# A change to a kernel

A Trainium2 kernel in raw Bass. Each change is traced through the code before it is run; then its result is given, and at the end why.

## The inputs

From the reference program:

~~~python
kernel_name = 'mk_gnn_preln_d4_gnn_r8_c6f7a5'
~~~

The reference program's inputs, by name, type and shape:

~~~text
x: float32 [6250, 96]
src: int32 [200000]
dst: int32 [200000]
edge_attr_32: float32 [200000, 32]
L0_gnn_W_in: float32 [96, 96]
L0_gnn_b_in: float32 [96]
L0_gnn_gcn_W: float32 [3, 96, 96]
L0_gnn_gcn_b: float32 [3, 96]
L0_gnn_W_out: float32 [96, 96]
L0_gnn_b_out: float32 [96]
L1_gnn_W1: float32 [96, 96]
L1_gnn_b1: float32 [96]
L1_gnn_a1: float32 [1]
L1_gnn_W2: float32 [96, 96]
L1_gnn_b2: float32 [96]
L2_gnn_mW1: float32 [128, 96]
L2_gnn_mb1: float32 [96]
L2_gnn_mW2: float32 [96, 96]
L2_gnn_mb2: float32 [96]
L2_gnn_gW1: float32 [128, 96]
L2_gnn_gb1: float32 [96]
L2_gnn_gW2: float32 [96, 1]
L2_gnn_gb2: float32 [1]
L2_gnn_uW1: float32 [192, 96]
L2_gnn_ub1: float32 [96]
L2_gnn_uW2: float32 [96, 96]
L2_gnn_ub2: float32 [96]
L2_gnn_ln_g: float32 [96]
L2_gnn_ln_b: float32 [96]
L3_gnn_qW: float32 [96, 96]
L3_gnn_kW: float32 [96, 96]
L3_gnn_vW: float32 [96, 96]
~~~

## The kernel

This version passes the check below. Parts that the changes do not touch are left out, as marked.

~~~python
from contextlib import ExitStack
import numpy as np
import concourse.bass as bass
from concourse import mybir
F32 = mybir.dt.float32
BF16 = mybir.dt.bfloat16
F16 = mybir.dt.float16
I32 = mybir.dt.int32
ALU = mybir.AluOpType
ACT = mybir.ActivationFunctionType
AX_X = mybir.AxisListType.X
N = 6250
EDGES = 200000
D = 96
ED = 32
HEADS = 4
DH = D // HEADS
P = 128
TILES = -(-N // P)
NPAD = TILES * P
FULL = N // P
REST = N - FULL * P
GRP = 4
GROUPS = -(-TILES // GRP)
CH = P
U = 14
# ... lines 27 to 35 left out
BANKS = 7
assert U == 2 * BANKS
ROOM = 16
# ... lines 39 to 62 left out
assert PER // MARK == HOMES
# ... lines 64 to 66 left out
assert SUB * LAGS <= P
DEPTH = 4
assert QG * SETS == GRPS and QG <= P and E % ROW == 0
# ... lines 70 to 72 left out
BOUNDED = ("W_in_T", "gcn_T0", "gcn_T1", "gcn_T2", "W_out_T", "L1_gnn_W1", "L1_gnn_W2")
HEADS_TOP, HEADS_UNIT = 4.0, 64.0
assert D * HEADS_TOP * HEADS_UNIT < 32768.0
HALF = (TILES + 1) // 2
DEEP = 6
assert TILES % DEEP == 1 and DEEP % 2 == 0
GW = 3 * D
BIASES = ["L0_gnn_b_in", "L0_gnn_b_out", "L1_gnn_b1", "L1_gnn_b2", "L2_gnn_mb1", "L2_gnn_gb1", "L2_gnn_mb2",
          "L2_gnn_ub1", "L2_gnn_ub2", "L2_gnn_ln_g", "L2_gnn_ln_b"]
WEIGHTS = ["W_in_T", "gcn_T0", "gcn_T1", "gcn_T2", "W_out_T", "L1_gnn_W1", "L1_gnn_W2", "mW1_x", "gW1_x",
           "L2_gnn_mW2", "uW1_x", "uW1_a", "L2_gnn_uW2", "L3_gnn_qW", "L3_gnn_kW", "L3_gnn_vW"]
C_ID, C_TRI, C_IOTA = 0, P, 2 * P
# ... lines 85 to 88 left out
C_OPEN = C_BOUND + SETS
C_SPARE = C_OPEN + 1
C_W = C_SPARE + 1
ZERO_ROW = E + 1
# ... lines 93 to 98 stand in the diff
LAG = 3
SLOTS = 4
MT = 7
CHUNKS = TILES // MT
RING = 3
assert CHUNKS * MT == TILES
# ... lines 105 to 107 left out
assert MT - GRP <= GRP and (NPAD - (GROUPS - 1) * SB) * GRP <= SB
HIGH, LOW = float(np.exp(np.float32(10.0))), float(np.exp(np.float32(-10.0)))
def shape_constants():
    c = np.zeros((P, C_W), np.float32)
    c[:, C_ID:C_ID + P] = np.eye(P)
# ... lines 113 to 121 left out
def build(nc, x, src, dst, row_heads, src_rows, dst_rows, edge_t, consts, weights, bias, gcn_b, scalars, gate_w, mg_edge, qk_w, out):
# ... lines 123 to 138 left out
    with ExitStack() as ctx:
# ... lines 140 to 145 left out
        X = sb("X", [P, TILES, D])
        H = sb("H", [P, TILES, D])
        T = sb("T", [P, TILES, D])
        VA = sb("VA", [P, TILES * (D + AW)])
        V = VA[:, 0:TILES * D].rearrange("p (t f) -> p t f", t=TILES)
        AGG = VA[:, TILES * D:].rearrange("p (t f) -> p t f", t=TILES)
        KV = VA[:, 0:TILES * 2 * D].rearrange("p (t f) -> p t f", t=TILES)
        GA = sb("GA", [P, 2 * ROOM * (GW + 2 * D)])
        G = GA[:, 0:2 * U * GW].rearrange("p (h u f) -> p h u f", h=2, u=U)
        A = GA[:, 2 * U * GW:2 * U * (GW + 2 * D)].rearrange("p (h u f) -> p h u f", h=2, u=U)
# ... lines 156 to 161 stand in the diff
        di = [sb(f"di{h}", [CH, U], I32) for h in (0, 1)]
        ai = [sb(f"ai{h}", [CH, U], I32) for h in (0, 1)]
        flags = sb("flags", [CH, 4])
# ... lines 165 to 171 left out
        C = sb("C", [P, C_W])
# ... lines 173 to 175 left out
        B = sb("B", [P, len(BIASES) + 3, D])
# ... lines 177 to 186 left out
        st = sb("st", [P, 5, TILES])
# ... lines 188 to 195 left out
        a_flat = GA[:, 2 * U * GW:]
# ... lines 197 to 215 left out
        spread = ea_flat[:, 0:6 * TILES].rearrange("p (t k) -> p t k", k=6)
# ... lines 217 to 285 left out
        Vt = GA[:, NPAD:2 * NPAD].rearrange("p (t e f) -> p t e f", t=TILES, e=HEADS)
# ... lines 287 to 293 left out
        after = SLOTS * HEADS * SB
        ident_b = VA[:, after:after + P // 2].bitcast(F16)
# ... lines 296 to 346 left out
        scaled_ready = sem("scaled_ready")
# ... lines 348 to 353 left out
        stats_wanted = sem("stats_wanted")
        stats_ready = sem("stats_ready")
# ... lines 356 to 374 left out
        gelu_wanted = sem("gelu_wanted")
# ... lines 376 to 385 left out
        weighted = onehot_ready
# ... lines 387 to 393 left out
        rows_landed = [[sem(f"rows_landed{h}_{k}") for k in range(BANKS)] for h in (0, 1)]
        both_rows = [*rows_landed[0], *rows_landed[1]]
        scattered = [[both_rows[n * ACCS + a] if n * ACCS + a < 2 * BANKS else sem(f"scattered{n}_{a}")
# ... lines 397 to 401 left out
        values_cleared = sem("values_cleared")
# ... lines 403 to 405 left out
        nodes_free = sem("nodes_free")
# ... lines 407 to 423 left out
        def first(i):
# ... lines 425 to 429 left out
        def tiles(eng, body, n):
# ... lines 431 to 444 left out
        def passed(eng, s):
            eng.sem_inc(s, 1)
# ... lines 447 to 469 left out
        def tiles_of(b):
            return range(GRP * b, min(GRP * b + GRP, TILES))
# ... lines 472 to 485 left out
        def _(sp):
            def load(to, of):
                sp.dma_start(to, of).then_inc(inputs_landed, 16)
            sp.dma_start(heads_i, row_heads.unsqueeze(0).to_broadcast((QG, E // ROW))).then_inc(consts_landed, 16)
            sp.dma_start(C[:, :], consts).then_inc(consts_landed, 16)
# ... lines 491 to 495 left out
            sp.dma_start(X[:, 0:FULL, :], by_tile(x[0:FULL * P, :])).then_inc(nodes_in, 16)
            sp.dma_start(X[0:REST, FULL, :], x[FULL * P:N, :]).then_inc(nodes_in, 16)
# ... lines 498 to 514 left out
            def put_tables(k, *tables):
                for g in range(GROUPS):
                    sp.wait_ge(table_ready, (k - 1) * GROUPS + g + 1)
                    group = slice(GRP * g, min(GRP * g + GRP, TILES))
                    for to, of in tables:
                        sp.dma_start(by_tile(to)[:, group, :], of[:, group, :]).then_inc(table_stored, 16)
# ... lines 521 to 611 left out
            def masks(m):
# ... lines 613 to 615 left out
                elif m < RING:
                    sp.wait_ge(nodes_free, 2)
# ... lines 618 to 622 left out
            def put_out(k):
                sp.wait_ge(out_ready, k + 1)
                full = slice(GRP * k, min(GRP * k + GRP, FULL))
                if full.stop > full.start:
                    sp.dma_start(by_tile(out[0:FULL * P, :])[:, full, :], X[:, full, :]).then_inc(out_stored, 16)
            def attention():
                for b in range(GROUPS):
                    for c in range(CHUNKS):
                        masks(b * CHUNKS + c)
                        if c == 5 and b:
                            put_out(b - 1)
                put_out(GROUPS - 1)
                sp.dma_start(out[FULL * P:N, :], X[0:REST, FULL, :]).then_inc(out_stored, 16)
                sp.wait_ge(out_stored, 16 * GROUPS)
            def way(fast):
# ... lines 638 to 661 left out
                for k, piece in enumerate(pieces):
                    sp.wait_ge(out_ready, k + 1)
                    full = slice(piece.start, min(piece.stop, FULL))
                    sp.dma_start(by_tile(out[0:FULL * P, :])[:, full, :], X[:, full, :]).then_inc(out_stored, 16)
                sp.dma_start(out[FULL * P:N, :], X[0:REST, FULL, :]).then_inc(out_stored, 16)
# ... lines 667 to 670 left out
        def _(pool):
# ... lines 672 to 678 left out
            for k in range(SETS):
                gather(win_d[:, k, :], dst.unsqueeze(1), base_i[:, k:k + 1], dst_found)
            pool.wait_ge(finds_wanted, 3)
            for k in range(SETS):
                for j in range(SUBS):
                    n = k * SUBS + j
                    gather(win_s[:, k, j * P:(j + 1) * P], src.unsqueeze(1), runs_at[:, n:n + 1], sources_found)
            def add_biases():
                def add_bias(d):
# ... lines 688 to 691 left out
                    bias_row = B[:, len(BIASES):len(BIASES) + 1, :].to_broadcast([P, 2, D])
# ... lines 693 to 696 left out
            def sum_pass():
                pool.wait_ge(sources_landed, 16)
                pool.wait_ge(table_stored, 16 * GROUPS * 2)
                for k in range(2 * ITER):
                    for j in range(U):
                        if j % 2 == 0:
# ... lines 703 to 711 stand in the diff
                pool.wait_ge(nodes_landed, 32)
                for h in (0, 1):
                    pool.wait_ge(sums_stored[h], 16 * ITER)
# ... lines 715 to 717 left out
            def scatter_pass(n, stored):
                def gathers(h, i):
                    if not first(i):
# ... lines 721 to 746 left out
                with pool.Fori(1, ITER) as i:
                    gathers(0, i)
                    scatters(1, i + (-1))
                    gathers(1, i)
# ... lines 751 to 767 stand in the diff
                    op = pool.tensor_tensor(X[:, group, :], X[:, group, :], H[:, group, :], ALU.add)
                op.then_inc(nodes_free, 1)
                for n in range(len(STEPS_A)):
                    for pair in (0, 1):
                        e = slot[n % SLOTS][:, 2 * pair:2 * pair + 2, 0:cols_of(n)]
                        pool.wait_ge(exps_ready, 3 * n + 2 * pair + 1)
                        pool.tensor_scalar(e, e, HIGH, LOW, ALU.min, ALU.max).then_inc(clipped, 1)
            def way(fast):
                if fast:
                    add_biases()
                    sum_pass()
                    attention()
# ... lines 780 to 788 left out
        def _(pe):
            pe.wait_ge(inputs_landed, 16 * n_inputs)
            pe.wait_ge(consts_landed, 32)
            ident = C[:, C_ID:C_ID + P]
            at = {}
            def turn_limits(step):
# ... lines 795 to 800 left out
                else:
                    mm = pe.matmul(p_top[:, 2 * P:2 * P + 4], C[0:1, C_TRI:C_TRI + P], limits[0:1, 2:6], start=True,
# ... lines 803 to 949 left out
            def join_weights():
# ... lines 951 to 953 left out
                pe.transpose(p_tr[k % 2][0:D, P:2 * P], B[:, BIASES.index("L2_gnn_mb2"), :], ident).then_inc(turned, 1)
# ... lines 955 to 960 left out
            def update_nodes():
# ... lines 962 to 977 left out
                for g in range(GROUPS + 1):
                    if g < GROUPS:
                        pe.wait_ge(ends_landed[g], 16 * len(tiles_of(g)))
# ... lines 981 to 1016 left out
            def sum_pass():
                pe.wait_ge(hT_ready, at["turn"])
                pe.wait_ge(product_used, at["mm"])
                def edges(m):
# ... lines 1021 to 1023 left out
                    wait(pe, gelu_done, m - BANKS + 1)
# ... lines 1025 to 1041 left out
                pe.wait_ge(gelu_done, BANKS * BATCHES)
# ... lines 1043 to 1056 left out
            def dense_heads(h_in):
                assert at["stage"] + 1 == FAST_STAGES
                pe.wait_ge(weights_landed, 16)
                def turn(g):
                    k = at["turn"] + g
                    pe.wait_ge(nodes_ready, FAST_STAGES + g)
                    wait(pe, hT_ready, k - 1)
                    for t in tiles_of(g):
                        o = (t - GRP * g) * P
                        mm = pe.transpose(p_tr[k % 2][0:D, o:o + P], h_in[:, t, 0:D], ident)
                    mm.then_inc(turned, 1)
                turn(0)
                for g in range(GROUPS):
                    if g + 1 < GROUPS:
                        turn(g + 1)
                    k = at["turn"] + g
                    pe.wait_ge(hT_ready, k + 1)
                    wait(pe, q_ready, g - 1)
                    wait(pe, k_ready, g - 1)
                    for c in (0, 1):
                        mm = pe.matmul(p_e[2 * (g % 2) + c][:, 0:across(g)], Wqk[:, c, :], hT[:, k % 2, 0:across(g)],
                                       start=True, stop=True)
                    mm.then_inc(turned_ready, 1)
                    wait(pe, product_used, at["mm"] - 1)
                    for t in tiles_of(g):
                        o = t - GRP * g
                        mm = pe.matmul(p_mm[at["mm"] % 2][:, o * D:(o + 1) * D], hT[:, k % 2, o * P:(o + 1) * P],
                                       W[:, WEIGHTS.index("L3_gnn_vW"), :], start=True, stop=True)
                    mm.then_inc(product, 1)
                    at["mm"] += 1
                at["turn"] += GROUPS
            def attention():
# ... lines 1089 to 1145 left out
                pe.wait_ge(values_cleared, 3)
# ... lines 1147 to 1157 left out
            def way(fast):
# ... lines 1159 to 1168 left out
                for n in range(3):
                    if n:
                        dense(H, [f"gcn_T{n}"], by_group=fast and n == 1, scaled=fast)
# ... lines 1172 to 1174 left out
                dense(H, ["W_out_T"])
                dense(H, ["L1_gnn_W1"], by_group=True)
                convolution(3)
                dense(H, ["L1_gnn_W2"], scaled=fast)
                convolution(4)
                dense(H, ["mW1_x", "gW1_x"], by_group=True)
                if fast:
                    join_weights()
                dense(H, ["uW1_x"])
                if fast:
                    sum_pass()
                else:
                    scatter_pass(GATE)
                    dense(AGG, ["L2_gnn_mW2"])
                    dense(V, ["uW1_a"])
                if not fast:
                    dense(T, ["L2_gnn_uW2"])
                if fast:
                    dense_heads(H)
                    attention()
                else:
                    dense(H, ["L3_gnn_qW", "L3_gnn_kW", "L3_gnn_vW"], by_group=True)
                    scatter_pass(ATTEND)
            both_ways(pe, way)
# ... lines 1199 to 1208 stand in the diff
                    op = act.activation(H[:, t, :], X[:, t, :], ACT.Square, bias=st[:, 3, t:t + 1],
                                        accum_out=st[:, 0, t:t + 1])
                op.then_inc(stats_ready, 1)
                at.update(root=1)
                root()
            def first_layer():
                act.wait_ge(stats_wanted, 3)
                def scaled(g):
                    for t in tiles_of(g):
                        op = act.activation(H[:, t, :], X[:, t, :], ACT.Relu, bias=st[:, 4, t:t + 1],
                                            scale=st[:, 2, t:t + 1])
                        if t == 0:
                            op.then_inc(stats_ready, 1)
# ... lines 1222 to 1224 left out
                for g in range(GROUPS):
# ... lines 1226 to 1233 left out
                    act.activation(hT_all[:, g * SB:g * SB + across(g)], p_mm[g % 2][0:D, 0:across(g)], ACT.Relu,
                                   bias=b_in[:, 0:1]).then_inc(product_used, 1)
            def first_part(g, mm, n):
                act.wait_ge(product_used, mm + max(g, 1) + 1)
                group = slice(GRP * g, min(GRP * g + GRP, TILES))
                act.activation(parts[:, group, 0, :], T[:, group, :], ACT.Identity, scale=scales[:, n, 0:1]
# ... lines 1240 to 1265 left out
            def move_counts():
# ... lines 1267 to 1282 left out
                def spread(d, b):
# ... lines 1284 to 1291 left out
                def take_sums(d, b):
# ... lines 1293 to 1296 left out
                    act.activation(terms[:, b, :, :].rearrange("p k f -> p (k f)"), p_tr[b][:, 0:PARTS * D],
                                   ACT.Identity, scale=dinv_s[:, bass.ds(d, 1)]).then_inc(conv_used, 1)
# ... lines 1299 to 1326 left out
            def update_nodes():
                before = at["turn"], at["mm"]
                def keep(width, cols):
                    k = at["turn"]
                    act.wait_ge(turned, k + 1)
                    if k - before[0] >= 2:
                        act.wait_ge(product, before[1] + k - before[0] - 1)
                    act.activation(hT_sums[0:width, k % 2, 0:cols], p_tr[k % 2][0:width, 0:cols], ACT.Copy
                                   ).then_inc(hT_ready, 1)
                    at["turn"] += 1
                for g in range(GROUPS + 1):
                    if g < GROUPS:
                        keep(MW, across(g))
                    if g:
                        keep(D, across(g - 1))
                    if g < GROUPS:
                        at["mm"] += 1
                        group = slice(GRP * g, GRP * g + len(tiles_of(g)))
                        act.wait_ge(product_used, at["mm"])
# ... lines 1346 to 1351 stand in the diff
                for g in range(GROUPS):
                    for t in tiles_of(g):
                        op = act.activation(H[:, t, :], V[:, t, :], ACT.Identity, bias=st[:, 4, t:t + 1],
                                            scale=st[:, 2, t:t + 1])
                        if t == 0:
                            op.then_inc(stats_ready, 1)
                    op.then_inc(scaled_ready, 1)
            def gate(n, to):
                act.wait_ge(logit_ready, n + 1)
                act.activation(to, small[:, 0, 0:U], ACT.Sigmoid, bias=sc[0:CH, 1:2]).then_inc(gate_ready, 1)
            def sum_pass():
                def gate_of(n):
                    act.wait_ge(logit_ready, n + 1)
                    act.activation(gates, small[:, 0, 0:U], ACT.Tanh, bias=half_bias, scale=0.5).then_inc(gate_ready, 1)
                for n in range(BATCHES):
                    h = n % 2
                    wait(act, sums_ready[h], n // 2)
                    for k in range(BANKS):
                        act.wait_ge(hidden_ready, BANKS * n + k + 1)
# ... lines 1371 to 1376 left out
            def scatter_pass(n):
                base = n * 2 * ITER
                def body(i):
                    for h in (0, 1):
# ... lines 1381 to 1392 left out
                            cp = act.activation(R[:, h, 4 * k:4 * k + n_u, 0:width(n)],
                                                p_c[k][0:CH, :].rearrange("p (u f) -> p u f", u=4)[:, 0:n_u, 0:width(n)],
                                                ACT.Copy)
# ... lines 1396 to 1402 stand in the diff
                        act.wait_ge(product, at["mm"] + g - 1)
# ... lines 1404 to 1414 stand in the diff
                    cols = cols_of(n)
                    e = slot[n % SLOTS][:, :, 0:cols]
                    act.wait_ge(scores_ready, 2 * n + 1)
                    wait(act, summed, n - SLOTS + 1)
                    act.activation(e[:, 0:2, :], p_pair[:, :, 0:cols], ACT.Exp, scale=HEADS_UNIT ** -2).then_inc(exps_ready, 1)
                    act.wait_ge(scores_ready, 2 * n + 2)
                    act.activation(e[:, 2, :], p_e[2][:, 0:cols], ACT.Exp, scale=HEADS_UNIT ** -2).then_inc(exps_ready, 1)
                    if b and n == FIRST_A[b] + LAG:
                        keep_heads(b - 1, n)
                    act.activation(e[:, 3, :], p_last[n % 2][:, 0:cols], ACT.Exp, scale=HEADS_UNIT ** -2).then_inc(exps_ready, 1)
                    if b and n == FIRST_A[b] + LAG - 1:
                        move_heads(b - 1)
                move_heads(GROUPS - 1)
                keep_heads(GROUPS - 1, len(STEPS_A) + LAG)
# ... lines 1429 to 1438 left out
            def way(fast):
                at.update(turn=GROUPS, mm=GROUPS, root=stats_first)
# ... lines 1441 to 1445 left out
                root()
# ... lines 1447 to 1452 left out
                root()
# ... lines 1454 to 1457 left out
                root()
# ... lines 1459 to 1465 left out
                else:
                    scatter_pass(GATE)
                    dense()
                    dense()
# ... lines 1470 to 1482 stand in the diff
        @block.vector
        def _(dve):
            at = {}
            nodes = [P, TILES, D]
            agg = AGG[:, :, 0:D]
            def per_node(ap):
                return ap.unsqueeze(2).to_broadcast(nodes)
            def bias_index(name):
                return BIASES.index(name) if name in BIASES else len(BIASES) + int(name)
            def per_feature(name):
                return B[:, bias_index(name), :].unsqueeze(1).to_broadcast(nodes)
            dve.memset(key_d[:, 0:LAGS], -1).then_inc(keys_cleared, 1)
            dve.memset(key_d[:, LAGS + STEPS:wide], 1 << 30).then_inc(keys_cleared, 1)
            dve.memset(X[:, FULL, :], 0.0).then_inc(bd_cleared, 1)
# ... lines 1497 to 1516 left out
            dve.tensor_reduce(st[:, 3, :], X[:, :, :], AX_X, ALU.add)
            dve.drain()
            dve.tensor_scalar(st[:, 3, :], st[:, 3, :], -1.0 / D, None, ALU.mult).then_inc(stats_wanted, 1)
# ... lines 1520 to 1547 left out
            def rsqrt(plus, times=None):
                at["root"] += 1
                if times is None:
                    dve.tensor_scalar(st[:, 0, :], st[:, 0, :], plus, None, ALU.add).then_inc(stats_wanted, 1)
                else:
                    dve.tensor_scalar(st[:, 0, :], st[:, 0, :], times, plus, ALU.mult, ALU.add).then_inc(stats_wanted, 1)
                dve.drain()
                dve.wait_ge(stats_ready, at["root"])
# ... lines 1556 to 1565 left out
            def invert_spread():
                dve.wait_ge(stats_ready, 1)
# ... lines 1568 to 1571 left out
                dve.tensor_tensor(st[:, 4, :], st[:, 3, :], st[:, 2, :], ALU.mult).then_inc(stats_wanted, 1)
# ... lines 1573 to 1621 left out
            def bound_weights(step):
                inner = limits[0:1, 0:1]
                if step == 0:
                    first = WEIGHTS.index(BOUNDED[0])
# ... lines 1626 to 1665 left out
            def prepare_lists(s):
# ... lines 1667 to 1677 left out
                dve.sem_inc(lists_ready, 1)
            def mark_pairs():
# ... lines 1680 to 1707 left out
                dve.sem_inc(conv_used, 1)
                dve.sem_inc(terms_added, 2)
# ... lines 1710 to 1731 left out
            def degrees():
# ... lines 1733 to 1741 left out
                def onehots(i):
                    for h in (0, 1):
# ... lines 1744 to 1749 left out
                        dve.tensor_tensor(hi_bits[h][:, :, 0:TILES],
                                          dst_hi[:, at_batch(i, h)].unsqueeze(2).to_broadcast([CH, U, TILES]),
                                          C[0:CH, C_IOTA:C_IOTA + TILES].unsqueeze(1).to_broadcast([CH, U, TILES]),
# ... lines 1753 to 1759 left out
                dve.tensor_copy(st[:, 4, :], p_e[2][:, 0:TILES])
                dve.memset(st[:, 0, :], 1.0)
                dve.drain()
                dve.tensor_tensor_scan(st[:, 3, :], st[:, 0, :], st[:, 4, :], 0.0, ALU.mult, ALU.add)
                dve.drain()
                dve.tensor_tensor(st[:, 3, :], st[:, 3, :], st[:, 4, :], ALU.subtract)
                dve.drain()
                dve.tensor_tensor(st[:, 3, :], st[:, 3, :], p_e[1][:, 0:TILES], ALU.add)
                dve.drain()
                dve.tensor_scalar(ends[:, :], st[:, 3, :], -1.0, 0.0, ALU.add, ALU.max)
                dve.drain()
            def measure(of, one):
                dve.bn_stats(out=spread[:, one, :].rearrange("p o k -> p (o k)"),
                             in_=of[:, one, :].rearrange("p o f -> p (o f)"))
            def measure_group(of, g):
                dve.drain()
                for t in tiles_of(g):
                    measure(of, slice(t, t + 1))
            def invert_spreads():
                evens, odds = spread[:, :, 1], spread[:, :, 4]
                dve.drain()
                dve.tensor_tensor(st[:, 3, :], evens, odds, ALU.add)
                dve.tensor_tensor(st[:, 2, :], evens, odds, ALU.subtract)
                dve.tensor_tensor(st[:, 0, :], spread[:, :, 2], spread[:, :, 5], ALU.add)
                dve.drain()
                dve.tensor_scalar(st[:, 3, :], st[:, 3, :], 0.5, None, ALU.mult)
                dve.tensor_tensor(st[:, 2, :], st[:, 2, :], st[:, 2, :], ALU.mult)
                dve.drain()
                dve.scalar_tensor_tensor(out=st[:, 0, :], in0=st[:, 2, :], scalar=D / 4.0, in1=st[:, 0, :], op0=ALU.mult,
# ... lines 1789 to 1794 stand in the diff
                                           ALU.mult)
                op.then_inc(nodes_ready, 1)
            def norm_group(g):
                group = slice(GRP * g, GRP * g + len(tiles_of(g)))
                def pair(k):
                    return st[:, k, group].unsqueeze(2).to_broadcast([P, len(tiles_of(g)), D])
                dve.tensor_tensor(H[:, group, :], X[:, group, :], pair(3), ALU.subtract)
                dve.drain()
                dve.scalar_tensor_tensor(out=H[:, group, :], in0=H[:, group, :], scalar=0.0, in1=pair(2), op0=ALU.max,
                                         op1=ALU.mult).then_inc(nodes_ready, 1)
            def split_group(g, n):
                group = slice(GRP * g, min(GRP * g + GRP, TILES))
                dve.wait_ge(cast_ready, n * GROUPS + g + 1)
                dve.scalar_tensor_tensor(out=parts[:, group, 1, :], in0=T[:, group, :], scalar=scales[:, n, 0:1],
                                         in1=parts[:, group, 0, :], op0=ALU.mult, op1=ALU.subtract).then_inc(parts_ready, 1)
# ... lines 1810 to 1824 left out
            def dense(tos, ready=False, biases=None, factor=None, base=None, table=False,
                      split=None, listed=False, ahead=None, behind=None):
                if ready:
                    dve.sem_inc(nodes_ready, 1)
                if ahead:
                    for g in range(AHEAD):
                        ahead(g)
                for g in range(GROUPS):
                    for tiles_in in bank_tiles(g, len(tos)):
                        dve.wait_ge(product, at["mm"] + 1)
                        n_t = len(tiles_in)
                        group = slice(tiles_in.start, tiles_in.stop)
# ... lines 1837 to 1853 left out
                    if table:
                        dve.drain()
                        dve.sem_inc(table_ready, 1)
# ... lines 1857 to 1876 left out
            def finish_tile(one, held, used, finish):
                sums = tile_sums
                dve.scalar_tensor_tensor(out=sums, in0=held[:, 0:D].unsqueeze(1), scalar=dinv_s[:, one], in1=T[:, one, :],
                                         op0=ALU.mult, op1=ALU.add)
                dve.drain()
                dve.scalar_tensor_tensor(out=sums, in0=held[:, D:2 * D].unsqueeze(1), scalar=dinv_s[:, one], in1=sums,
# ... lines 1883 to 1886 left out
            def adjacency(n, bias_name, finish):
                m = n - 1
                if m == 0:
                    add_feature(X[:, :, :], "L0_gnn_b_out")
                def tile(d, b, r):
# ... lines 1892 to 1895 left out
                    if n in (1, 3):
                        dve.tensor_reduce(tops[:, bass.ds(d, 1)], H[:, bass.ds(d, 1), :], AX_X, ALU.max,
# ... lines 1898 to 1910 left out
            def gated(n, hid, row, gate):
                dve.tensor_tensor(M[:, :, 0:D], hid[:, :, D:2 * D],
                                  row.unsqueeze(1).to_broadcast([CH, U, D]), ALU.mult)
                dve.drain()
                dve.tensor_reduce(small[:, 0, 0:U], M[:, :, 0:D], AX_X, ALU.add).then_inc(logit_ready, 1)
                dve.wait_ge(gate_ready, n + 1)
                dve.tensor_tensor(M[:, :, 0:D], hid[:, :, 0:D], gate.unsqueeze(2).to_broadcast([CH, U, D]), ALU.mult)
                return dve.tensor_copy(M[:, :, D:MW], gate.unsqueeze(2))
            def sum_pass():
                dve.tensor_copy(gate_row, gw2[0:CH, :])
                dve.tensor_scalar(half_bias, sc[0:CH, 1:2], 0.5, None, ALU.mult)
                dve.drain()
                for n in range(BATCHES):
                    h = n % 2
                    dve.drain()
                    dve.wait_ge(gelu_done, BANKS * (n + 1))
                    hid = A[0:CH, h, :, :]
                    dve.tensor_tensor(M[:, :, 0:D], hid[:, :, D:2 * D], gate_row.unsqueeze(1).to_broadcast([CH, U, D]),
# ... lines 1929 to 1932 left out
                    dve.scalar_tensor_tensor(out=M[:, :, 0:D], in0=gates.unsqueeze(2).to_broadcast([CH, U, D]), scalar=1.0,
                                             in1=hid[:, :, 0:D], op0=ALU.add, op1=ALU.mult)
                    dve.tensor_scalar(M[:, :, D:MW], gates.unsqueeze(2), 1.0, None, ALU.add)
                    for j in range(U):
# ... lines 1937 to 1943 left out
                        op = dve.scalar_tensor_tensor(out=R[:, h, j, 0:MW], in0=before, scalar=keep[:, step:step + 1],
                                                      in1=M[:, j, 0:MW], op0=ALU.mult, op1=ALU.add)
                    op.then_inc(sums_ready[h], 1)
                for g in range(GROUPS + 1):
                    if g < GROUPS:
                        n_t = len(tiles_of(g))
# ... lines 1950 to 1954 left out
                    if g:
                        n_t = len(tiles_of(g - 1))
                        group = slice(GRP * (g - 1), GRP * (g - 1) + n_t)
                        dve.wait_ge(product, at["mm"] + 1)
                        dve.tensor_tensor(V[:, group, :], p_mm[at["mm"] % 2][:, 0:n_t * D].rearrange(
# ... lines 1960 to 1965 stand in the diff
                dve.wait_ge(lists_landed[h], (i + (n * ITER + 1)) * 32)
                dve.wait_ge(krow_landed[h], i * 16 + (n * ITER * 16 + 16))
                if not first(i):
                    dve.wait_ge(comb_ready, i * 2 + (h - 1 + n * 2 * ITER))
                wait_scattered(dve, n, i, h)
                dve.tensor_tensor(same[h], krow[:, h, :, :], key[:, :].unsqueeze(2).to_broadcast([CH, U, CH]),
                                  ALU.is_equal)
                dve.drain()
                dve.tensor_tensor(stmp, same[h],
                                  C[0:CH, C_BEFORE:C_BEFORE + CH].unsqueeze(1).to_broadcast([CH, U, CH]), ALU.mult)
                dve.drain()
                dve.tensor_reduce(small[:, 2, 0:U], stmp, AX_X, ALU.max)
                dve.tensor_scalar(small[:, 3, 0:U], key[:, :], C[0:CH, C_TRASH:C_TRASH + 1], -1.0, ALU.subtract,
# ... lines 1979 to 1983 left out
            def attend(i, h):
# ... lines 1985 to 1993 left out
                return dve.tensor_tensor(M[:, :, 0:D].rearrange("p u (e f) -> p u e f", e=HEADS),
                                         v.rearrange("p u (e f) -> p u e f", e=HEADS),
                                         M[:, :, D:AW].unsqueeze(3).to_broadcast([CH, U, HEADS, DH]), ALU.mult)
            def finish_attention(piece):
# ... lines 1998 to 2000 left out
                dve.reciprocal(weights_sum, weights_sum)
                dve.drain()
                for e in range(HEADS):
                    part = AGG[:, piece, e * DH:(e + 1) * DH]
                    dve.tensor_tensor(part, part, AGG[:, piece, D + e:D + e + 1].to_broadcast(
                        [P, piece.stop - piece.start, DH]), ALU.mult)
                dve.drain()
                dve.tensor_tensor(X[:, piece, :], X[:, piece, :], AGG[:, piece, 0:D], ALU.add).then_inc(out_ready, 1)
            def scatter_pass(n):
                dve.wait_ge(table_stored, 16 * GROUPS * (n + 1 if n < CONVS else CONVS + 2 if n == GATE else CONVS + 4))
                def body(i):
                    for h in (0, 1):
# ... lines 2013 to 2024 left out
                        dve.sem_inc(msg_ready, 1)
                        dve.sem_inc(gathered_used[h], 1)
                turns(dve, body)
                for k, piece in enumerate(pieces):
                    dve.wait_ge(acc_landed[k], 16 * ACCS * (n + 1))
                    cols = slice(piece.start * AW, piece.stop * AW)
# ... lines 2031 to 2034 left out
                        finish_attention(piece)
                if n < ATTEND:
                    dve.memset(g_flat, 0.0).then_inc(zeros_wanted, 1)
# ... lines 2038 to 2044 stand in the diff
                    for k, (to, ready) in enumerate(((qT[g][:, :, 0:across(g)], q_ready), (kT[:, :, nodes], k_ready))):
                        dve.wait_ge(firsts_ready, 2 * g + k + 1)
                        dve.scalar_tensor_tensor(out=to[:, 1, :], in0=p_e[2 * (g % 2) + k][:, 0:across(g)],
                                                 scalar=HEADS_UNIT, in1=to[:, 0, :], op0=ALU.mult,
                                                 op1=ALU.subtract).then_inc(ready, 1)
                    dve.wait_ge(product, at["mm"] + 1)
                    dve.tensor_copy(Vt[:, GRP * g:GRP * g + n_t, :, 0:DH],
# ... lines 2052 to 2059 stand in the diff
                sums = heads_t[:, 0:n_t * P].rearrange("p (t e f) -> p t e f", t=n_t, e=HEADS)
                of = X[:, GRP * b:GRP * b + n_t, :]
                dve.drain()
                if part == 0:
                    dve.wait_ge(heads_used, b + 1)
                    dve.tensor_scalar(rec[:, 0:n_t, :], sums[:, :, :, DH], 1e-8, None, ALU.add)
                if part == 1:
                    dve.reciprocal(rec[:, 0:n_t, :], rec[:, 0:n_t, :])
                if part == 2:
                    dve.tensor_tensor(done_t[:, 0:n_t, :].rearrange("p t (e f) -> p t e f", e=HEADS), sums[:, :, :, 0:DH],
                                      rec[:, 0:n_t, :].unsqueeze(3).to_broadcast([P, n_t, HEADS, DH]), ALU.mult)
                if part == 3:
                    dve.tensor_tensor(of, of, done_t[:, 0:n_t, :], ALU.add).then_inc(out_ready, 1)
            def attention():
                for n, (b, ds) in enumerate(STEPS_A):
                    dve.wait_ge(mask_ready, n + 1)
                    for pair in (0, 1):
                        e = slot[n % SLOTS][:, 2 * pair:2 * pair + 2, 0:cols_of(n)]
                        dve.wait_ge(clipped, 2 * n + pair + 1)
                        dve.tensor_tensor(e, e, p_mm[n % 2][:, 0:cols_of(n)].unsqueeze(1).to_broadcast(
                            [P, 2, cols_of(n)]), ALU.mult).then_inc(weighed, 1)
                    if b and LAG <= n - FIRST_A[b] < LAG + 4:
                        finish_heads(b - 1, n - FIRST_A[b] - LAG)
                for part in range(4):
                    finish_heads(GROUPS - 1, part)
            def way(fast):
                at.update(mm=GROUPS, root=stats_first, table=0)
# ... lines 2087 to 2119 left out
                for n in range(3):
                    convolution(n, str(n), relu_step)
                    if not fast or n:
                        dve.drain()
                        dve.sem_inc(nodes_ready, 1)
                dense([X], base=X, behind=lambda g: measure_group(X, g))
                invert_spreads()
                def prelu(of, tmp):
                    dve.tensor_scalar(tmp[:, of, :], sums_of(of), 0.0, sc[:, 0:1], ALU.min, ALU.mult)
                    dve.drain()
                    dve.scalar_tensor_tensor(out=H[:, of, :], in0=sums_of(of), scalar=0.0, in1=tmp[:, of, :],
# ... lines 2131 to 2133 left out
                dve.sem_inc(nodes_ready, 1)
                def to_x(of, tmp):
                    dve.tensor_tensor(X[:, of, :], X[:, of, :], sums_of(of), ALU.add)
                    dve.drain()
                    for one in [of] if fast else [slice(t, t + 1) for t in range(TILES)]:
                        measure(X, one)
                convolution(4, "L1_gnn_b2", to_x)
                if fast:
                    dve.sem_inc(nodes_settled, 1)
                invert_spreads()
                dense([T, V], biases=["L2_gnn_mb1", "L2_gnn_gb1"], table=True, ahead=norm_group)
# ... lines 2145 to 2152 left out
                add_feature(H[:, :, :], "L2_gnn_ub2")
                add_feature(X[:, :, :], "L2_gnn_ln_b")
                dve.drain()
                if fast:
                    sum_pass()
                    dve.sem_inc(gelu_wanted, 1)
                else:
                    scatter_pass(GATE)
                    dve.sem_inc(nodes_ready, 1)
                    gates_bias = a_flat[:, 0:TILES * D].rearrange("p (t f) -> p t f", t=TILES)
                    dve.tensor_tensor(gates_bias, per_node(AGG[:, :, D:MW].rearrange("p t f -> p (t f)")),
                                      per_feature("L2_gnn_mb2"), ALU.mult)
                    dve.drain()
                    dense([V], base=gates_bias)
                    dense([T], ready=True, base=T)
# ... lines 2168 to 2194 stand in the diff
            both_ways(dve, way)
def kernel(**inputs):
    import concourse.bacc as _bacc
    from concourse.bass_utils import run_bass_kernel_spmd as _run
# ... lines 2199 to 2208 left out
    arrays = {
# ... lines 2210 to 2215 left out
        "bias": np.stack([a[k] for k in BIASES]),
# ... lines 2217 to 2220 left out
        "qk_w": np.stack([np.pad(a[k].reshape(D, HEADS, DH), ((0, 0), (0, 0), (0, HW - DH))).reshape(D, P)
# ... lines 2222 to 2233 left out
~~~

## The check

Each version is built for the chip and then run in the instruction-level simulator with its race detector on. The run must end, and the outputs must be finite and agree with the reference within bounds. A version can fail by a data race, a semaphore race, a deadlock, NaN or inf, wrong values, a read of memory that it has not written, or a refusal by the build. The simulator fills memory that was never written with NaN and refuses most reads of bytes that still belong to an earlier tile. The race detector takes semaphore waits and drains, with what follows from them, as order. Queue order serves between TensorE's matmuls and transposes, except in the row-tile case below; on another engine it does not order a compute instruction's write after an earlier compute instruction's read, whatever the distance. It also counts as data races, when nothing orders them, two engines on one PSUM bank and 32-partition quadrant, reads included; two matmuls from different row tiles of one tiling mode into one bank and quadrant; and two Pool instructions in which different Q7 cores both read or both write the same 16 partitions, the cores being counted from each operand's start partition. A wait on an engine's compute instruction covers its earlier compute instructions. Most reads of SBUF or PSUM bytes last written under another tensor's name are refused, padding included.

## Change 1, to the kernel above

~~~diff
--- before.py
+++ after.py
@@ -93,6 +93,13 @@
 CONVS = 5
 GATE, ATTEND = CONVS, CONVS + 1
 AHEAD = 3
+EARLY = 5
+ROOT_AT = EARLY + 1
+LATE_ROOT = 3
+SCALE_AT = EARLY + 3
+SUM_AT = EARLY + 5
+LATE_SUMS = {0: (6, 7, 8), 1: (9, 10), 2: (11, 12)}
+assert SCALE_AT + EARLY <= GROUPS
 FAST_STAGES = 4 + 4 * GROUPS + 1
 HW = 32
 SB = GRP * P
@@ -156,6 +163,7 @@
         R = sb("R", [CH, 2, U, AW])
         Mr = sb("M", [CH, ROOM, AW])
         M = Mr[:, 0:U, :]
+        early, late = range(0, EARLY), range(EARLY, GROUPS)
         EA = sb("EA", [P, 2, UG, CH])
         keep = sb("keep", [CH, STEPS])
         si = [sb(f"si{h}", [CH, U], I32) for h in (0, 1)]
@@ -703,9 +711,6 @@
                             wait(pool, hidden_ready, BANKS * (k - 2) + j // 2 + 1)
                         gather(G[0:CH, k % 2, j, 0:2 * D], table_mg, sources[:, U * k + j:U * k + j + 1],
                                rows_landed[k % 2][j // 2])
-                        if j % 2:
-                            m = 2 * U * (GW + 2 * D) + BANKS * k + j // 2
-                            pool.memset(GA[:, m:m + 1], 0.0)
                 pool.wait_ge(sums_ready[1], ITER)
                 pool.indirect_dma_start(out=run_m, out_offset=bass.IndirectOffsetOnAxis(ap=open_at[:, 0:1], axis=0),
                                         in_=R[:, 1, U - 1, :], in_offset=None, compute_op=ALU.add).then_inc(open_added, 16)
@@ -751,17 +756,17 @@
                     scatters(0, i)
                 scatters(1, ITER - 1)
             def attention():
-                pool.wait_ge(gelu_wanted, 1)
-                pool.memset(Vt[:, :, :, DH + 1:], 0.0).then_inc(values_cleared, 1)
-                pool.tensor_copy(ident_b, C[:, C_ID:C_ID + P]).then_inc(values_cleared, 1)
-                pool.drain()
-                pool.memset(Vt[:, :, :, DH:DH + 1], 1.0).then_inc(values_cleared, 1)
                 for g in range(GROUPS):
                     n_t = len(tiles_of(g))
                     group = slice(GRP * g, GRP * g + n_t)
                     pool.wait_ge(scaled_ready, g + 1)
                     pool.tensor_tensor(H[:, group, :], H[:, group, :], B[:, BIASES.index("L2_gnn_ln_g"), :].unsqueeze(1)
                                        .to_broadcast([P, n_t, D]), ALU.mult).then_inc(weighted, 1)
+                pool.wait_ge(gelu_wanted, 1)
+                pool.memset(Vt[:, :, :, DH + 1:], 0.0).then_inc(values_cleared, 1)
+                pool.tensor_copy(ident_b, C[:, C_ID:C_ID + P]).then_inc(values_cleared, 1)
+                pool.drain()
+                pool.memset(Vt[:, :, :, DH:DH + 1], 1.0).then_inc(values_cleared, 1)
                 for g in range(GROUPS):
                     group = slice(GRP * g, GRP * g + len(tiles_of(g)))
                     pool.wait_ge(nodes_ready, FAST_STAGES + g)
@@ -1199,10 +1204,11 @@
         @block.scalar
         def _(act):
             at = {}
-            def root():
+            def root(tiles=range(GROUPS)):
+                s = slice(GRP * tiles.start, min(GRP * tiles.stop, TILES))
                 at["root"] += 1
                 act.wait_ge(stats_wanted, at["root"])
-                act.activation(st[:, 1, :], st[:, 0, :], ACT.Sqrt).then_inc(stats_ready, 1)
+                act.activation(st[:, 1, s], st[:, 0, s], ACT.Sqrt).then_inc(stats_ready, 1)
             def norm_nodes():
                 act.wait_ge(stats_wanted, 1)
                 for t in range(TILES):
@@ -1346,6 +1352,20 @@
                         act.activation(T[:, group, :], T[:, group, :], ACT.Gelu).then_inc(gelu_nodes, 1)
                     if g:
                         at["mm"] += 1
+                    if g == ROOT_AT:
+                        root(early)
+                    if SCALE_AT <= g < SCALE_AT + EARLY:
+                        scale_group(g - SCALE_AT, first=g == SCALE_AT)
+            def scale_group(g, first):
+                if first:
+                    at["root"] += 1
+                    act.wait_ge(stats_wanted, at["root"])
+                for t in tiles_of(g):
+                    op = act.activation(H[:, t, :], V[:, t, :], ACT.Identity, bias=st[:, 4, t:t + 1],
+                                        scale=st[:, 2, t:t + 1])
+                    if first and t == GRP * g:
+                        op.then_inc(stats_ready, 1)
+                op.then_inc(scaled_ready, 1)
             def scale_nodes():
                 at["root"] += 1
                 act.wait_ge(stats_wanted, at["root"])
@@ -1396,7 +1416,7 @@
                         cp.then_inc(comb_ready, 1)
                 turns(act, body)
             def dense_heads():
-                for g in range(GROUPS):
+                def keep(g):
                     k = at["turn"]
                     act.wait_ge(turned, k + 1)
                     if g >= 2:
@@ -1404,11 +1424,21 @@
                     act.activation(hT[:, k % 2, 0:across(g)], p_tr[k % 2][0:D, 0:across(g)], ACT.Copy
                                    ).then_inc(hT_ready, 1)
                     at["turn"] += 1
+                for g in range(EARLY, EARLY + 3):
+                    scale_group(g, first=g == EARLY)
+                keep(0)
+                for g in range(GROUPS):
+                    if g + 1 < GROUPS:
+                        keep(g + 1)
                     act.wait_ge(turned_ready, g + 1)
                     act.activation(qT[g][:, 0, 0:across(g)], p_e[2 * (g % 2)][:, 0:across(g)], ACT.Identity,
                                    scale=HEADS_UNIT).then_inc(firsts_ready, 1)
                     act.activation(kT[:, 0, g * SB:g * SB + across(g)], p_e[2 * (g % 2) + 1][:, 0:across(g)], ACT.Identity,
                                    scale=HEADS_UNIT).then_inc(firsts_ready, 1)
+                    for n in range(EARLY + 3 + 2 * g, min(EARLY + 5 + 2 * g, GROUPS)):
+                        scale_group(n, first=False)
+                    if g == LATE_ROOT:
+                        root(late)
                 at["mm"] += GROUPS
             def attention():
                 for n, (b, ds) in enumerate(STEPS_A):
@@ -1470,13 +1500,15 @@
                     act.wait_ge(gelu_wanted, 1)
                     act.activation(T[:, :, :], T[:, :, :], ACT.Gelu).then_inc(gelu_nodes, 1)
                     dense()
-                root()
-                scale_nodes()
-                root()
                 if fast:
+                    root(late)
+                    root(early)
                     dense_heads()
                     attention()
                 else:
+                    root()
+                    scale_nodes()
+                    root()
                     dense(3)
                     scatter_pass(ATTEND)
             both_ways(act, way)
@@ -1789,6 +1821,46 @@
                                          op1=ALU.add)
                 dve.drain()
                 rsqrt(1e-5, 1.0 / D)
+            def ask_spread(tiles):
+                s = slice(GRP * tiles.start, min(GRP * tiles.stop, TILES))
+                evens, odds = spread[:, s, 1], spread[:, s, 4]
+                dve.drain()
+                dve.tensor_tensor(st[:, 3, s], evens, odds, ALU.add)
+                dve.tensor_tensor(st[:, 2, s], evens, odds, ALU.subtract)
+                dve.tensor_tensor(st[:, 0, s], spread[:, s, 2], spread[:, s, 5], ALU.add)
+                dve.drain()
+                dve.tensor_scalar(st[:, 3, s], st[:, 3, s], 0.5, None, ALU.mult)
+                dve.tensor_tensor(st[:, 2, s], st[:, 2, s], st[:, 2, s], ALU.mult)
+                dve.drain()
+                dve.scalar_tensor_tensor(out=st[:, 0, s], in0=st[:, 2, s], scalar=D / 4.0, in1=st[:, 0, s], op0=ALU.mult,
+                                         op1=ALU.add)
+                dve.drain()
+                at["root"] += 1
+                dve.tensor_scalar(st[:, 0, s], st[:, 0, s], 1.0 / D, 1e-5, ALU.mult, ALU.add).then_inc(stats_wanted, 1)
+                return at["root"]
+            def take_spread(tiles, asked):
+                s = slice(GRP * tiles.start, min(GRP * tiles.stop, TILES))
+                dve.wait_ge(stats_ready, asked)
+                dve.reciprocal(st[:, 2, s], st[:, 1, s])
+                dve.drain()
+                dve.tensor_tensor(st[:, 1, s], st[:, 2, s], st[:, 2, s], ALU.mult)
+                dve.drain()
+                dve.tensor_tensor(st[:, 1, s], st[:, 1, s], st[:, 0, s], ALU.mult)
+                dve.drain()
+                dve.tensor_scalar(st[:, 1, s], st[:, 1, s], -0.5, 1.5, ALU.mult, ALU.add)
+                dve.drain()
+                dve.tensor_tensor(st[:, 2, s], st[:, 2, s], st[:, 1, s], ALU.mult)
+                dve.drain()
+            def want_scaled(tiles):
+                s = slice(GRP * tiles.start, min(GRP * tiles.stop, TILES))
+                at["root"] += 1
+                dve.scalar_tensor_tensor(out=st[:, 4, s], in0=st[:, 3, s], scalar=-1.0, in1=st[:, 2, s], op0=ALU.mult,
+                                         op1=ALU.mult).then_inc(stats_wanted, 1)
+            def add_normed(g):
+                group = slice(GRP * g, GRP * g + len(tiles_of(g)))
+                dve.wait_ge(weighted, g + 1)
+                dve.tensor_tensor(X[:, group, :], X[:, group, :], H[:, group, :], ALU.add)
+                measure_group(X, g)
             def centre_tiles(g):
                 for t in tiles_of(g):
                     op = dve.tensor_scalar(H[:, t, :], X[:, t, :], st[:, 3, t:t + 1], st[:, 2, t:t + 1], ALU.subtract,
@@ -1960,6 +2032,13 @@
                             "p (t f) -> p t f", t=n_t), H[:, group, :], ALU.add).then_inc(product_used, 1)
                         at["mm"] += 1
                         measure_group(V, g - 1)
+                    if g == EARLY:
+                        asked = ask_spread(early)
+                    if g == SCALE_AT - 1:
+                        take_spread(early, asked)
+                        want_scaled(early)
+                    if SUM_AT <= g < SUM_AT + EARLY:
+                        add_normed(g - SUM_AT)
                 dve.drain()
             def leaders(n, i, h):
                 key = si[h] if n == ATTEND else di[h]
@@ -2038,7 +2117,7 @@
             def dense_heads():
                 for g in range(AHEAD):
                     norm_group(g)
-                dve.wait_ge(values_cleared, 3)
+                add_normed(EARLY)
                 for g in range(GROUPS):
                     n_t = len(tiles_of(g))
                     nodes = slice(g * SB, g * SB + across(g))
@@ -2052,8 +2131,18 @@
                                     p_mm[at["mm"] % 2][:, 0:n_t * D].rearrange("p (t e f) -> p t e f", t=n_t, e=HEADS)
                                     ).then_inc(product_used, 1)
                     at["mm"] += 1
-                    if g + AHEAD < GROUPS:
+                    if g + AHEAD < EARLY:
                         norm_group(g + AHEAD)
+                    for n in LATE_SUMS.get(g, ()):
+                        add_normed(n)
+                    if g == LATE_ROOT - 1:
+                        asked = ask_spread(late)
+                    if g == LATE_ROOT:
+                        take_spread(late, asked)
+                        norm_group(EARLY)
+                    if g >= LATE_ROOT and g + AHEAD < GROUPS:
+                        norm_group(g + AHEAD)
+                dve.wait_ge(values_cleared, 3)
                 dve.drain()
             def finish_heads(b, part):
                 n_t = len(tiles_of(b))
@@ -2168,27 +2257,31 @@
                     dve.sem_inc(gelu_wanted, 1)
                     dve.wait_ge(gelu_nodes, 1)
                     dense([V], ready=True, base=H, behind=lambda g: measure_group(V, g))
+                if fast:
+                    asked_late = ask_spread(late)
+                    for g in range(GROUPS + 1 - SUM_AT, EARLY):
+                        add_normed(g)
+                    asked_early = ask_spread(early)
+                    take_spread(late, asked_late)
+                    want_scaled(late)
+                    take_spread(early, asked_early)
+                    dense_heads()
+                    dve.sem_inc(nodes_free, 1)
+                    attention()
+                    return
                 invert_spreads()
                 at["root"] += 1
                 dve.scalar_tensor_tensor(out=st[:, 4, :], in0=st[:, 3, :], scalar=-1.0, in1=st[:, 2, :], op0=ALU.mult,
                                          op1=ALU.mult).then_inc(stats_wanted, 1)
                 for g in range(GROUPS):
                     group = slice(GRP * g, GRP * g + len(tiles_of(g)))
-                    if fast:
-                        dve.wait_ge(weighted, g + 1)
-                    else:
-                        dve.wait_ge(scaled_ready, g + 1)
-                        dve.tensor_tensor(H[:, group, :], H[:, group, :], B[:, bias_index("L2_gnn_ln_g"), :].unsqueeze(1)
-                                          .to_broadcast([P, len(tiles_of(g)), D]), ALU.mult)
-                        dve.drain()
+                    dve.wait_ge(scaled_ready, g + 1)
+                    dve.tensor_tensor(H[:, group, :], H[:, group, :], B[:, bias_index("L2_gnn_ln_g"), :].unsqueeze(1)
+                                      .to_broadcast([P, len(tiles_of(g)), D]), ALU.mult)
+                    dve.drain()
                     dve.tensor_tensor(X[:, group, :], X[:, group, :], H[:, group, :], ALU.add)
                     measure_group(X, g)
                 invert_spreads()
-                if fast:
-                    dense_heads()
-                    dve.sem_inc(nodes_free, 1)
-                    attention()
-                    return
                 dense([T, KV[:, :, 0:D], KV[:, :, D:2 * D]], table=True, ahead=norm_group)
                 add_to_x(H[:, :, :])
                 scatter_pass(ATTEND)
~~~

### Trace

1. Hunks in order.
- Constants: EARLY=5, ROOT_AT=6, LATE_ROOT=3, SCALE_AT=8, SUM_AT=10, LATE_SUMS; ranges `early` and `late`.
- Pool `sum_pass`: the one-column memsets of GA go.
- Pool `attention`: the H-times-gain loop moves ahead of the `gelu_wanted` wait and the Vt and `ident_b` writes.
- ACT: `root` takes a group range; `update_nodes` gains `root(early)` and `scale_group` for 0..4; `dense_heads` runs `keep` one group ahead and scales 5..12; `way` is reordered.
- DVE: new `ask_spread`, `take_spread`, `want_scaled`, `add_normed` on st, spread, X, H; hooks in `sum_pass` and `dense_heads`; the wait on `values_cleared` moves to the loop's end; the fast tail is rewritten.

2. Sizes. N=6250 gives TILES=49, GROUPS=13. `early` is tiles 0:20, `late` 20:49. SCALE_AT+EARLY=13, so the assert holds. Scaling at g=8..12 covers groups 0..4. `SUM_AT <= g < 15` with g to 13 sums groups 0..3, and `range(GROUPS + 1 - SUM_AT, EARLY)` is range(4,5), the missing group 4.

3. Do the root counts agree? From base r, DVE issues: ask early r+1, want early r+2, ask late r+3, ask early (X) r+4, want late r+5, ask late (X) r+6. ACT issues: `root(early)`, `scale_group(0, first)`, `root(late)`, `root(early)`, `scale_group(5, first)`, `root(late)`: the same six with the same slices. Each increments `stats_ready` once, since `t == GRP * g` picks one tile. The waits use r+1, r+3, r+4, r+6. They meet in order, and ACT alone raises `stats_ready` here.

4. Can the first part deadlock? DVE at g=7 waits for r+1, made by ACT at the end of its g=6. That needs r+1 wanted, issued by DVE at g=5 after `measure_group(V, 4)`, and the ordinary work of trip 6, which DVE served before its own trip 7 hook. ACT at g=8 waits for r+2, issued at the end of DVE g=7. DVE g=10 waits `weighted` 1: ACT scales group 0 at g=8, Pool multiplies, DVE adds. Pool must not be held at `gelu_wanted`, which DVE raises only after `sum_pass`. The moved loop stands before that wait, so the circle is absent. Last trip: g=13 needs `weighted` 4, scaled at ACT g=11.

5. H, V and st in that part. DVE reads H for V of group g-1; ACT overwrites H of group g-8 after `stats_wanted` r+2, which covers the DVE reads of groups 0..4. The second `ask_spread(early)` rewrites st[:,2] and st[:,3] that ACT read in scaling. `add_normed(4)` has waited `weighted` 5, hence `scaled_ready` 5, hence all five scalings. Spread entries are remeasured after the drain in `measure_group`; their earlier DVE readers precede drains. Inside ask and take, dependent steps have drains between them, which guard against the stale same-engine reads of the Vector page of the Trainium skill's account.

6. Trips of `dense_heads`. ACT scales 5,6,7, then at g=0: 8,9; g=1: 10,11; g=2: 12. DVE sums 5 before the loop, 6,7,8 at g=0, 9,10 at g=1, 11,12 at g=2. Each need is met by ACT before its loop or in a trip no later than the DVE trip, and in the trips those scalings follow the firsts with no wait of their own on DVE's sums. Norms come as 0,1,2, then 3 at g=0, 4 at g=1, none at g=2, 5 and 6 at g=3, then 7..12 at g=4..9.

7. Does PE starve? At trip g it calls `turn(g + 1)`. Trip 3 needs norm 4 (DVE g=1). Trip 4 needs norm 5, issued at the end of DVE g=3, which needs only PE trip 3 and ACT `root(late)` at ACT g=3. ACT g=3 first runs `keep(4)`, needing turn 4, present. No cycle. At g=12, `g + 1 < GROUPS` stops both.

8. `keep(g+1)` ahead of the firsts: it writes hT[(g+1)%2], last read by PE trip g-1. Its wait is `product >= mm + g`, the product of trip g-1, after both readers. For keep(0) and keep(1) the `turned` wait covers PE's earlier matmuls. PE gets to trip g-1's product with only older counts, `product_used` and `q_ready` among them. The p_tr bank is guarded by PE's wait on `hT_ready` k-1. No bank is opened to two engines.

9. Late st: DVE at g=2 rewrites st[:,2..3] late while ACT scales late groups? `add_normed(12)` at that trip precedes the ask and waits `weighted` 13. Closed. ACT's `root(late)` at g=3 writes st[:,1] after r+6. `norm_group(5)` follows `take_spread`'s last drain. Pool's later X additions wait `nodes_ready` per group, raised by the norm after its X read.

10. Are the live ranges of V and spread now too long? V late is read by ACT, and spread written by DVE, while qT and kT are written. Vt is GA 6272:12544. The definitions of qT and kT are left out, so their overlap cannot be tested. Nothing printed puts them in VA or EA.

11. Vt without the early wait. DVE writes `Vt[..., 0:DH]`, 24 of each 32 columns; Pool concurrently writes columns 24 and 25..31. The bytes are disjoint, so no order is needed if addresses are compared element by element. A detector working on bounding ranges would object. Former GA readers are ordered: DVE waited for `gelu_done` and for products before. PE attention still waits `values_cleared` 3, and DVE waits it before `nodes_free`.

12. Removed memsets: columns from 13440 on, with no printed reader; no semaphore went with them. Gathers keep `rows_landed`. Operands of the new DVE and ACT instructions are SBUF fp32 slices of the shapes used before or narrower ones, so legality is unchanged. The `ident_b` copy is only later than before, ahead of the same waits.

13. Weighing: counts, trips and hazards close on printed lines. The riskiest access is DVE's Vt write beside Pool's memsets, closed by the disjoint column ranges; the unprinted placement of qT is the remaining doubt. The forecast is a pass.

Verdict before the run: it passes the check (chance of passing: 73 in 100).

### Result

The version passed the check. It also gave the right result on a Trainium2 chip.

## Why change 1 passed

A near version failed with a data race:

~~~text
RaceCondition: Single-core race (core 0)
WRITE(st) without proper synchronization with prior op READ(st) which is Activation instruction #2201, but this WRITE is only synchronized with Activation instructions through #2200.
Prior Instruction I-43671 : ACT Activation wait:S[stats_wanted]>=9 out=[dt.float32@st_set+49:[[245, 128], [1, 49]]] in=[dt.float32@st_set:[[245, 128], [1, 49]], 0, 1, 0] func=ActivationFunctionType.Sqrt  update:S[stats_ready]++1
Current Instruction I-54677 : DVE TensorTensor out=[dt.float32@st_set:[[245, 128], [1, 20]]] in=[dt.float32@EA_set+2:[[1024, 128], [6, 20]], dt.float32@EA_set+5:[[1024, 128], [6, 20]]] op=AluOpType.add 
~~~

From that version to this one (the hunks that bear on the fault; 3 others are left out):

~~~diff
--- before.py
+++ after.py
@@ -164,4 +164,5 @@
         Mr = sb("M", [CH, ROOM, AW])
         M = Mr[:, 0:U, :]
+        early, late = range(0, EARLY), range(EARLY, GROUPS)
         EA = sb("EA", [P, 2, UG, CH])
         keep = sb("keep", [CH, STEPS])
@@ -1204,8 +1205,9 @@
         def _(act):
             at = {}
-            def root():
+            def root(tiles=range(GROUPS)):
+                s = slice(GRP * tiles.start, min(GRP * tiles.stop, TILES))
                 at["root"] += 1
                 act.wait_ge(stats_wanted, at["root"])
-                act.activation(st[:, 1, :], st[:, 0, :], ACT.Sqrt).then_inc(stats_ready, 1)
+                act.activation(st[:, 1, s], st[:, 0, s], ACT.Sqrt).then_inc(stats_ready, 1)
             def norm_nodes():
                 act.wait_ge(stats_wanted, 1)
@@ -1499,10 +1501,11 @@
                     act.activation(T[:, :, :], T[:, :, :], ACT.Gelu).then_inc(gelu_nodes, 1)
                     dense()
-                root()
                 if fast:
-                    root()
+                    root(late)
+                    root(early)
                     dense_heads()
                     attention()
                 else:
+                    root()
                     scale_nodes()
                     root()
~~~

The riskiest place is the fast tail. DVE runs `asked_late = ask_spread(late)`, `add_normed(4)` and `asked_early = ask_spread(early)` before its first `stats_ready` wait, in `take_spread(late, asked_late)`. DVE therefore rewrites row 0 of st for the early tiles while ACT may still be taking the late square root.

`act.activation(st[:, 1, s], st[:, 0, s], ACT.Sqrt)` keeps this right. With `root(late)`, s is 20:49; the early request writes columns 0:20. The two share no bytes, so no order is needed.

In the near version `root()` read and wrote all 49 columns. Its message names the pair: a Sqrt reading `st_set` over 49 columns (wait `stats_wanted` 9), and a DVE add writing `st_set` over 20 columns from spread columns 2 and 5. That add is the `st[:, 0, s]` line of `ask_spread(early)`, likely its second call, since the first comes before any late request. DVE was synchronized only through Activation #2200, and the Sqrt is #2201.

Slicing also parts the second root's write of `st[:, 1]` at 0:20 from the late work of `take_spread`; a full-width second root beside it was not run on its own. The rule, that a write needs order after another engine's read of the same bytes, comes from the message.

The trace in hindsight. One clause above is false: step 5 says that ACT read `st[:, 2]` and `st[:, 3]` in scaling, but `scale_group` reads rows 2 and 4. Row 3 is read by DVE alone there, so the step's conclusion stands. Steps 2 and 3 decided it: ranges 0:20 and 20:49, and six requests met by four roots and two scalings "with the same slices". They hold the real reason but do not state it: no step sets the `root(late)` read of row 0 against the second early request's write. Step 5 covers only rows 2 and 3 there, and step 13 calls the Vt write the riskiest access instead.

The pass settles for the checker that Vt columns 0..23 beside Pool's 24 and 25..31 raise no race, the doubt in step 11. It also settles step 10, which rested on the left-out qT and kT definitions. The version also gave the right result on a chip.

To carry over. When a change splits a shared statistics buffer into parts and asks for the second part before waiting for the first, check that the other engine's instruction reads and writes only its own part, not the whole row.
